# A change to a kernel

A Trainium2 kernel in raw Bass. Each change is traced through the code before it is run; then its result is given, and at the end why.

## The inputs

From the reference program:

~~~python
kernel_name = 'mk_seq_preln_d1_jaxref_r2_fae7c4'
~~~

The reference program's inputs, by name, type and shape:

~~~text
L0_attn_x: float32 [8, 2048, 512]
L0_attn_in_proj_w: float32 [512, 1536]
L0_attn_in_proj_b: float32 [1536]
L0_attn_short_w: float32 [512, 1, 3]
L0_attn_short_b: float32 [512]
L0_attn_fw1: float32 [1, 64]
L0_attn_fb1: float32 [64]
L0_attn_fw2: float32 [64, 128]
L0_attn_fb2: float32 [128]
L0_attn_fw3: float32 [128, 1024]
L0_attn_fb3: float32 [1024]
L0_attn_out_w: float32 [512, 512]
L0_attn_out_b: float32 [512]
L0_ffn_W: float32 [32, 512, 512]
L0_ffn_b: float32 [32, 512]
L0_ffn_ids: int32 [8]
L0_ffn_weights: float32 [8]
~~~

## The kernel

This version passes the check below. Parts that the changes do not touch are left out, as marked.

~~~python
from contextlib import ExitStack
import numpy as np
import concourse.bass as bass
from concourse import mybir
F32 = mybir.dt.float32
F32R = mybir.dt.float32r
I32 = mybir.dt.int32
ALU = mybir.AluOpType
ACT = mybir.ActivationFunctionType
P = 128
B = 8
L = 2048
C = 512
CT = C // P
N1H = P
N2 = L // N1H
N = 2 * L
SLOTS = P
ROWS = 2 * SLOTS
KG = 4
GROUPS = SLOTS // KG
GB = B + 1
# ... lines 23 to 28 left out
    n2 = np.arange(N2)[None, :, None]
# ... lines 30 to 33 left out
    s1 = np.zeros((N1H, N2, SLOTS, 2))
    s1[..., 0] = np.cos(ang)
    s1[..., 1] = -np.sin(ang)
# ... lines 37 to 43 left out
    s4 = np.zeros((SLOTS, 2, N2, N1H))
# ... lines 45 to 47 left out
    s4[0, 0] = 1.0 / N
    s4[0, 1] = sign.T / N
# ... lines 50 to 92 left out
        "s1": in_groups(s1.reshape(N1H, N2, ROWS), 2).astype(np.float32),
        "s1x": in_groups(s1x.reshape(1, ROWS), 1).astype(np.float32),
        "s4": in_groups(s4.reshape(ROWS, N2, N1H), 0).astype(np.float32),
# ... lines 96 to 99 left out
    shape = a.shape
    a = a.reshape(shape[:axis] + (GROUPS, KG, 2) + shape[axis + 1:])
    return np.ascontiguousarray(a.swapaxes(axis + 1, axis + 2)).reshape(shape)
def pipelined(eng, outer, tiles, stages):
    fill = max(lag for _, lag in stages)
    def step(i, s, last):
        for stage, lag in stages:
            t = s - lag
            if t >= tiles and not last:
                stage(i + 1, t - tiles)
            elif 0 <= t < tiles:
                stage(i, t)
    for s in range(fill):
        step(0, s, False)
    def one_pass(i, last):
        for s in range(fill, tiles + fill):
            step(i, s, last)
    one_pass(0, False)
    with eng.Fori(1, outer - 1) as i:
        one_pass(i, False)
    one_pass(outer - 1, True)
def old(b, t, n):
    return not (isinstance(b, int) and b * N2 + t < n)
def hyena_adapter_kernel(nc, x, in_w, in_b, short_w, short_b, fw1, fb1, fw2, fb2, fw3, fb3,
# ... lines 124 to 128 left out
    first_v = nc.dram_tensor("first_v", [B, C], F32, kind="Internal").ap()
    edge_f = nc.dram_tensor("edge_f", [2, P, N2 * C], F32, kind="Internal").ap()
    ad_mix = nc.dram_tensor("ad_mix", [P, CT, C], F32, kind="Internal").ap()
    ad_bias = nc.dram_tensor("ad_bias", [P, C], F32, kind="Internal").ap()
    def sem(name):
        return ctx.enter_context(nc.semaphore(name))
    def mm3(pe, out_ps, w_hi, w_lo, d_hi, d_lo, first, last):
# ... lines 136 to 142 stand in the diff
            def ps(name):
# ... lines 144 to 149 stand in the diff
            w2s = sb("w2s", [64, P])
# ... lines 151 to 154 left out
            b3s = sb("b3s", [1, C])
            b3c = sb("b3c", [P, CT])
            tapr = sb("tapr", [P, 3 * C])
# ... lines 158 to 167 stand in the diff
            g_before = sb("g_before", [1, C])
# ... lines 169 to 177 stand in the diff
            pT = [ps("pT0"), ps("pT1")]
            pB = [ps(f"pB{i}") for i in range(4)]
# ... lines 180 to 185 stand in the diff
            h2_ps = sem("p_h2_ps")
            h2_done = sem("p_h2_done")
            sliced = sem("p_sliced")
            H_ps = sem("p_H_ps")
            H_done = sem("p_H_done")
# ... lines 191 to 199 left out
            ht_ps = sem("p_ht_ps")
            ht_done = sem("p_ht_done")
            neg_done = sem("p_neg_done")
            cum_done = sem("p_cum_done")
# ... lines 204 to 209 stand in the diff
                sp.dma_start(w1c[:], fw1.rearrange("a (p b) -> p (a b)", b=1)).then_inc(net_in, 16)
# ... lines 211 to 215 left out
                sp.dma_start(tapr[:], short_w.rearrange("(o c) a w -> o (c a w)", o=1).partition_broadcast(P)).then_inc(taps_in, 16)
                sp.dma_start(s1[:], consts["s1"]).then_inc(mats_in, 16)
                sp.dma_start(s1x[:], consts["s1x"]).then_inc(mats_in, 16)
                with nc.allow_non_contiguous_dma(reason="words of bias and taps by channel, once"):
# ... lines 220 to 257 stand in the diff
                    act.activation(h2[:, 1 + q * C:1 + (q + 1) * C], pA[q % 2][:], ACT.Gelu, bias=b2c[:]).then_inc(h2_done, 1)
                def s1_copy(n2):
                    for j in range(2):
                        act.wait_ge(s1_ps, 2 * n2 + j + 1)
# ... lines 262 to 293 stand in the diff
                pe.wait_ge(h1_done, 1)
                for q in range(TQ):
                    if q >= 2:
                        pe.wait_ge(h2_done, q - 1)
# ... lines 298 to 304 stand in the diff
                    for j in range(2):
                        bank = pB[2 * (n2 % 2) + j]
                        if n2 >= 2:
                            pe.wait_ge(s1_out, 2 * (n2 - 1))
                        mm = pe.matmul(bank[:], s1[:, n2, j * P:(j + 1) * P], g[:, n2 % 2, :], start=True, stop=not edge_row)
                        if edge_row:
                            pe.wait_ge(before_done, 1)
                            mm = pe.matmul(bank[:], s1x[:, j * P:(j + 1) * P], g_before[:], start=False, stop=True)
                        mm.then_inc(s1_ps, 1)
                for e in range(N2 + 4):
                    if e < N2 + 2:
# ... lines 316 to 332 stand in the diff
            def _(dve):
                dve.wait_ge(net_in, 16 * 7)
                dve.tensor_copy(w3s[:], w3[:].rearrange("p (c two) -> p c two", two=2)[:, :, 1]).then_inc(sliced, 1)
# ... lines 336 to 350 stand in the diff
                    dve.wait_ge(tap01, n2 + 1)
                    dve.wait_ge(tap2, n2 + 1)
# ... lines 353 to 380 stand in the diff
            rstd = sb("frstd", [P, 2, SUB])
# ... lines 382 to 389 left out
            vh = sb("vh", [P, 2, C], F32R)
# ... lines 391 to 398 stand in the diff
            adb_sum = sb("adb_sum", [P, C])
            wgt = sb("wgt", [P, NIDS])
            idst = sb("idst", [1, NIDS], I32)
            psT = [ps("psT0"), ps("psT1")]
# ... lines 403 to 421 stand in the diff
            mv_done = sem("f_mv_done")
# ... lines 423 to 445 left out
            def group_no(b, t):
# ... lines 447 to 460 stand in the diff
                def load_adapter(b, t):
                    if t != 1:
                        return
                    which = sp.value_load(idst[0:1, b:b + 1] if isinstance(b, int) else idst[0:1, bass.ds(b, 1)],
# ... lines 465 to 501 left out
                for slot in range(2):
                    sp.wait_ge(s_stored[slot], 16 * 2 * B * Q // 2)
                    sp.wait_ge(x2_stored[slot], 16 * B * Q // 2)
# ... lines 505 to 517 stand in the diff
                    if old(b, t, 2):
                        act.wait_ge(t_ps, tile_no(b, t) - 1)
                    op = act.activation(xn[:, t % 2], xg[:, slot, t % SUB], ACT.Identity,
# ... lines 521 to 550 left out
            def _(pool):
                pool.memset(power[:], -0.5).then_inc(power_set, 1)
                pool.memset(eps[:], EPS).then_inc(power_set, 1)
# ... lines 554 to 560 stand in the diff
# ... lines 561 to 571 left out
                    pool.tensor_tensor(shift[:, slot], shift[:, slot], rstd[:, slot], ALU.mult).then_inc(norm_ready, 1)
                def v_low(b, t):
                    pool.wait_ge(v_hi, tile_no(b, t) + 1)
                    pool.tensor_tensor(vl[:, t % 2], v[:, t % 2], vh[:, t % 2].bitcast(F32), ALU.subtract).then_inc(v_lo, 1)
# ... lines 576 to 583 stand in the diff
                        pe.wait_ge(nt_lo, tile_no(b, t) - 1)
                    for kt in range(CT):
                        mm = pe.transpose(psT[t % 2][:, kt * P:(kt + 1) * P], xn[:, t % 2, kt * P:(kt + 1) * P], ident[:])
                    mm.then_inc(t_ps, 1)
# ... lines 588 to 605 left out
                def stage1(b, t):
                    pe.wait_ge(v_lo, tile_no(b, t) + 1)
                    for j in range(2):
                        if old(b, t, 1):
                            pe.wait_ge((s_out0, s_out1)[j], tile_no(b, t))
                        mm = mm3(pe, psS[j][:], s1h[:, t, j * P:(j + 1) * P], s1l[:, t, j * P:(j + 1) * P],
                                 vh[:, t % 2], vl[:, t % 2], True, True)
                        mm.then_inc(s_ps, 1)
# ... lines 614 to 628 stand in the diff
# ... lines 629 to 667 left out
                def s_copy(b, t):
                    slot = (t // SUB) % 2
                    dve.wait_ge(s_ps, 2 * tile_no(b, t) + 2)
                    if t % SUB == 0 and old(b, t, 2 * SUB):
# ... lines 672 to 678 stand in the diff
            def ps(name):
                return st.enter_context(nc.psum_tensor(name, [P, C], F32))
# ... lines 681 to 688 left out
            wo = sb("m_wo", [P, 2, B, C])
# ... lines 690 to 696 stand in the diff
            z_ps = sem("m_z_ps")
            zs_done = sem("m_zs_done")
# ... lines 699 to 702 left out
# ... lines 703 to 708 stand in the diff
            def data_no(i, t):
                return group(i, t) * B + t % GB - 1
# ... lines 711 to 721 left out
            def _(sp):
                sp.dma_start(mats[:], consts["mid"]).then_inc(small_in, 16)
                def load(i, t):
                    if t % GB:
                        return
                    par = t // GB
# ... lines 728 to 734 stand in the diff
                def stage2(i, t):
                    par = t // GB
                    if t % GB == 0:
# ... lines 738 to 748 left out
                def stage3(i, t):
# ... lines 750 to 752 left out
                    k = (t % GB - 1) % 2
                    pe.wait_ge(u_done, n + 1)
                    if not (early(i, t, 1) and t < 3):
# ... lines 756 to 761 stand in the diff
                    if t % GB:
                        return
                    par = t // GB
# ... lines 765 to 787 left out
                def store(i, t):
                    if t % GB != GB - 1:
                        return
                    par = t // GB
# ... lines 792 to 797 stand in the diff
            def _(pool):
                def cross_part(i, t):
                    if t % GB == 0:
# ... lines 801 to 811 left out
            def _(dve):
# ... lines 813 to 823 left out
                def product(i, t):
# ... lines 825 to 830 left out
                    if not (early(i, t, 1) and b < R):
# ... lines 832 to 855 stand in the diff
# ... lines 856 to 873 left out
            psC = [ps("b_psC0"), ps("b_psC1")]
# ... lines 875 to 890 stand in the diff
# ... lines 891 to 912 left out
            block = st.enter_context(nc.Block())
            def no(b, t):
# ... lines 915 to 931 stand in the diff
                    sp.dma_start(fin[:, t % 2], spec3[b].rearrange("(j p n) c -> n p j c", j=2, n=N2)[t]).then_inc(f_in[t % 2], 16)
                def load_gate(b, t):
# ... lines 934 to 936 left out
                def load_x(b, t):
# ... lines 938 to 950 stand in the diff
# ... lines 951 to 953 left out
                    pool.tensor_tensor(r, mv[:, 1:2], eps[:], ALU.add).then_inc(pow_step, 1)
# ... lines 955 to 958 left out
                    pool.tensor_tensor(m, m, r, ALU.mult).then_inc(norm_ready, 1)
                def correct(b, t):
# ... lines 961 to 966 stand in the diff
                                       v0b.to_broadcast([P, CT, P]), ALU.mult).then_inc(corr_step, 1)
                    pool.wait_ge(corr_step, no(b, t) + 1)
                    pool.tensor_tensor(corr[:, t % 2], corr[:, t % 2], edge[:, 1, t], ALU.add).then_inc(corr_done, 1)
                def bias_y(b, t):
# ... lines 971 to 973 left out
                    pool.tensor_tensor(yb[:, t % D], y[:, t % 2], bfr[:], ALU.add).then_inc(yb_done, 1)
# ... lines 975 to 985 stand in the diff
                        act.wait_ge(o_ps, no(b, t) - 1)
                    act.activation(oh[:, t % 2], o[:], ACT.Copy).then_inc(o_hi, 1)
# ... lines 988 to 1001 left out
                pipelined(act, B, N2, [(o_high, 1), (z_high, 3), (norm, 2), (store, 6)])
                for i in range(D):
# ... lines 1004 to 1016 stand in the diff
                        pe.wait_ge(a_done, no(b, t) - 1)
                    for ct in range(CT):
# ... lines 1019 to 1037 left out
                def adapt(b, t):
# ... lines 1039 to 1041 left out
                    for ct in range(CT):
                        mm = mm3(pe, psF[t % 2][:], zh[:, t % 2, ct * P:(ct + 1) * P], zl[:, t % 2, ct * P:(ct + 1) * P],
                                 wfh[:, ct], wfl[:, ct], ct == 0, ct == CT - 1)
                    mm.then_inc(ff_ps, 1)
# ... lines 1046 to 1056 stand in the diff
                def gate(b, t):
                    dve.wait_ge(corr_done, no(b, t) + 1)
                    dve.wait_ge(c_ps, no(b, t) + 1)
                    dve.tensor_tensor(corr[:, t % 2], psC[t % 2][:], corr[:, t % 2], ALU.add).then_inc(a_done, 1)
# ... lines 1061 to 1086 left out
                def finish(b, t):
                    dve.wait_ge(ff_ps, no(b, t) + 1)
                    dve.wait_ge(yb_done, no(b, t) + 1)
                    if old(b, t, D):
# ... lines 1091 to 1100 stand in the diff
def kernel(**inputs):
# ... lines 1102 to 1104 left out
    arrays, args, consts = {}, [], {}
    for name in _INS:
        a = np.ascontiguousarray(inputs[name])
        arrays[f"in_{name}_dram"] = a
        args.append(nc.dram_tensor(f"in_{name}_dram", a.shape, mybir.dt.from_np(a.dtype), kind="ExternalInput").ap())
# ... lines 1110 to 1112 left out
        consts[name] = nc.dram_tensor(f"const_{name}_dram", a.shape, mybir.dt.from_np(a.dtype), kind="ExternalInput").ap()
# ... lines 1114 to 1117 left out
~~~

## The check

Each version is built for the chip and then run in the instruction-level simulator with its race detector on. The run must end, and the outputs must be finite and agree with the reference within bounds. A version can fail by a data race, a semaphore race, a deadlock, NaN or inf, wrong values, a read of memory that it has not written, or a refusal by the build. The simulator fills memory that was never written with NaN and refuses most reads of bytes that still belong to an earlier tile.

## Change 1, to the kernel above

~~~diff
--- before.py
+++ after.py
@@ -136,7 +136,7 @@
         pe.matmul(out_ps, w_hi, d_hi, start=first, stop=False)
         pe.matmul(out_ps, w_hi, d_lo, start=False, stop=False)
         return pe.matmul(out_ps, w_lo, d_hi, start=False, stop=last)
-    def prep():
+    def prep(fc):
         with ExitStack() as st:
             def sb(name, shape, dt=F32):
                 return st.enter_context(nc.sbuf_tensor(name, shape, dt))
@@ -144,6 +144,8 @@
                 return st.enter_context(nc.psum_tensor(name, [P, C], F32))
             LP = L + 2
             TQ = L // C
+            HIGH_AT = (8, 10, 14, 17)
+            LOW_AT = (7, 9, 13, 15)
             pos = sb("pos", [64, L])
             w1c = sb("w1c", [64, 1])
             b1c = sb("b1c", [64, 1])
@@ -158,10 +160,12 @@
             tapc = sb("tapc", [P, CT, 3])
             minus_w2 = sb("minus_w2", [P, CT])
             sbc = sb("sbc", [P, CT])
-            h1 = sb("h1", [64, L])
+            h1 = pos
             h2 = sb("h2", [P, LP])
-            inside = sb("inside", [1, LP])
-            H = sb("H", [P, N2 + 2, C])
+            inside = sb("inside", [1, 3, P])
+            HR = 4
+            H = sb("H", [P, HR, C])
+            wraw = sb("wraw", [P, 2, 3 * C])
             g = sb("g", [P, 2, C])
             gx = sb("gx", [P, 2, C])
             gy = sb("gy", [P, 2, C])
@@ -169,9 +173,8 @@
             s1 = sb("ps1", [P, N2, ROWS])
             s1x = sb("ps1x", [1, ROWS])
             s1o = sb("s1o", [P, 2, 2, C])
-            ht = sb("ht", [P, L + 1])
+            ht = sb("ht", [P, 2, L + 1])
             cum = sb("cum", [P, L])
-            ones = sb("ones", [P, L])
             edge = sb("edge", [P, N2, P])
             edge2 = sb("edge2", [P, N2, P])
             pA = [ps("pA0"), ps("pA1")]
@@ -180,6 +183,12 @@
             net_in = sem("p_net_in")
             taps_in = sem("p_taps_in")
             mats_in = sem("p_mats_in")
+            w_in = [sem(f"p_w_in{i}") for i in range(2)]
+            w_high = sem("p_w_high")
+            w_low = sem("p_w_low")
+            s1_high = sem("p_s1_high")
+            s1_low = sem("p_s1_low")
+            consts_in = sem("p_consts_in")
             cols_in = sem("p_cols_in")
             zeroed = sem("p_zeroed")
             h1_done = sem("p_h1_done")
@@ -204,6 +213,10 @@
             edge_done = sem("p_edge_done")
             edge_stored = sem("p_edge_stored")
             block = st.enter_context(nc.Block())
+            def store_edges(pool, ct):
+                pool.wait_ge(edge_done, 2 * ct + 2)
+                for q, buf in ((0, edge), (1, edge2)):
+                    pool.dma_start(edge_f[q].rearrange("p (n c r) -> c p n r", n=N2, c=CT)[ct], buf[:]).then_inc(edge_stored, 16)
             @block.sync
             def _(sp):
                 sp.dma_start(pos[:], consts["pos"].partition_broadcast(64)).then_inc(net_in, 16)
@@ -220,38 +233,48 @@
                     sp.dma_start(b3c[:], fb3.rearrange("(c p two) -> p c two", p=P, two=2)[:, :, 1]).then_inc(cols_in, 16)
                     sp.dma_start(tapc[:], short_w.rearrange("(c p) a w -> p c (a w)", p=P)).then_inc(cols_in, 16)
                     sp.dma_start(sbc[:], short_b.rearrange("(c p) -> p c", p=P)).then_inc(cols_in, 16)
+                with nc.allow_non_contiguous_dma(reason="512 words of bias, once"):
+                    sp.dma_start(fc["bgc"][:], in_b.rearrange("(c p w) -> p c w", p=P, w=3)[:, :, 2]).then_inc(consts_in, 16)
+                sp.dma_start(fc["bv3"][:], in_b.rearrange("(a c) -> a c", a=1).partition_broadcast(P)).then_inc(consts_in, 16)
+                sp.dma_start(fc["ident"][:], consts["ident"]).then_inc(consts_in, 16)
+                for kt in range(2):
+                    sp.dma_start(wraw[:, kt], in_w[kt * P:(kt + 1) * P, :]).then_inc(w_in[kt], 16)
                 for n2 in range(N2):
                     sp.wait_ge(s1_out, 2 * n2 + 2)
                     for j in range(2):
                         sp.dma_start(spec1[B].rearrange("(j p n) c -> n p j c", j=2, n=N2)[n2][:, j, :],
                                      s1o[:, n2 % 2, j, :]).then_inc(s1_stored[n2 % 2], 16)
+                    if n2 in (7, 9):
+                        kt = 2 + (7, 9).index(n2)
+                        sp.wait_ge(w_low, 2 * (kt - 1))
+                        sp.dma_start(wraw[:, kt % 2], in_w[kt * P:(kt + 1) * P, :]).then_inc(w_in[kt % 2], 16)
                 for i in range(2):
                     sp.wait_ge(s1_stored[i], 16 * N2)
-                for ct in range(CT):
-                    sp.wait_ge(edge_done, 2 * ct + 2)
-                    for q, buf in ((0, edge), (1, edge2)):
-                        sp.dma_start(edge_f[q].rearrange("p (n c r) -> c p n r", n=N2, c=CT)[ct], buf[:]).then_inc(edge_stored, 16)
-                sp.wait_ge(edge_stored, 32 * CT)
+                sp.wait_ge(consts_in, 48)
             @block.gpsimd
             def _(pool):
                 pool.memset(inside[:], 1.0).then_inc(zeroed, 1)
                 pool.memset(h2[:, 0:1], 0.0).then_inc(zeroed, 1)
                 pool.memset(h2[:, LP - 1:LP], 0.0).then_inc(zeroed, 1)
-                pool.memset(ht[:, L:L + 1], 0.0).then_inc(zeroed, 1)
-                pool.memset(ones[:], 1.0).then_inc(zeroed, 1)
-                pool.wait_ge(zeroed, 5)
-                pool.memset(inside[:, 0:1], 0.0).then_inc(zeroed, 1)
-                pool.memset(inside[:, LP - 1:LP], 0.0).then_inc(zeroed, 1)
+                pool.memset(ht[:, :, L:L + 1], 0.0).then_inc(zeroed, 1)
+                pool.wait_ge(zeroed, 4)
+                pool.memset(inside[:, 0, 0:1], 0.0).then_inc(zeroed, 1)
+                pool.memset(inside[:, 1, P - 1:P], 0.0).then_inc(zeroed, 1)
                 tap = tapr[:].rearrange("p (c w) -> p w c", w=3)
                 pool.wait_ge(taps_in, 16)
                 for n2 in range(N2):
                     pool.wait_ge(H_done, n2 + 3)
                     if n2 >= 2:
                         pool.wait_ge(g_done, n2 - 1)
-                    pool.tensor_tensor(gy[:, n2 % 2], H[:, n2 + 2], tap[:, 2], ALU.mult).then_inc(tap2, 1)
+                    pool.tensor_tensor(gy[:, n2 % 2], H[:, (n2 + 2) % HR], tap[:, 2], ALU.mult).then_inc(tap2, 1)
+                    if n2 >= 4 and n2 % 4 == 0:
+                        store_edges(pool, n2 // 4 - 1)
+                store_edges(pool, CT - 1)
+                pool.wait_ge(edge_stored, 32 * CT)
             @block.scalar
             def _(act):
                 act.wait_ge(net_in, 16 * 7)
+                act.wait_ge(mats_in, 32)
                 act.activation(h1[:], pos[:], ACT.Gelu, bias=b1c[:], scale=w1c[:]).then_inc(h1_done, 1)
                 for q in range(TQ):
                     act.wait_ge(h2_ps, q + 1)
@@ -262,32 +285,51 @@
                         if n2 >= 2:
                             act.wait_ge(s1_stored[n2 % 2], 32 * (n2 // 2))
                         act.activation(s1o[:, n2 % 2, j, :], pB[2 * (n2 % 2) + j][:], ACT.Copy).then_inc(s1_out, 1)
+                def ht_copy(n):
+                    ct, q = n // TQ, n % TQ
+                    act.wait_ge(ht_ps, n + 1)
+                    if q == 0 and ct >= 2:
+                        act.wait_ge(cum_done, ct - 1)
+                    act.activation(ht[:, ct % 2, q * C:(q + 1) * C], pT[q % 2][:], ACT.Identity,
+                                   bias=b3c[:, ct:ct + 1]).then_inc(ht_done, 1)
+                def edges(ct, which):
+                    if which == 0:
+                        act.wait_ge(ht_done, (ct + 1) * TQ)
+                        act.wait_ge(zeroed, 6)
+                        if ct >= 1:
+                            act.wait_ge(edge_stored, 32 * ct)
+                        act.activation(edge[:], ht[:, ct % 2, 1:L + 1].rearrange("p (r n) -> p n r", n=N2), ACT.Copy,
+                                       scale=minus_w2[:, ct:ct + 1]).then_inc(edge_done, 1)
+                        return
+                    act.wait_ge(cum_done, ct + 1)
+                    act.activation(edge2[:], cum[:].rearrange("p (r n) -> p n r", n=N2), ACT.Copy,
+                                   scale=sbc[:, ct:ct + 1]).then_inc(edge_done, 1)
+                act.wait_ge(cols_in, 48)
+                act.activation(minus_w2[:], tapc[:, :, 2], ACT.Copy, scale=-1.0).then_inc(neg_done, 1)
+                act.wait_ge(neg_done, 1)
                 for e in range(N2 + 4):
                     if e < N2 + 2:
                         act.wait_ge(H_ps, e + 1)
-                        act.activation(H[:, e, :], pA[e % 2][:], ACT.Copy).then_inc(H_done, 1)
+                        if e >= HR:
+                            act.wait_ge(g_done, e - HR + 1)
+                        act.activation(H[:, e % HR, :], pA[e % 2][:], ACT.Copy).then_inc(H_done, 1)
                     if e >= 4:
                         s1_copy(e - 4)
-                act.wait_ge(cols_in, 48)
-                act.activation(minus_w2[:], tapc[:, :, 2], ACT.Copy, scale=-1.0).then_inc(neg_done, 1)
-                act.wait_ge(neg_done, 1)
-                for ct in range(CT):
-                    if ct >= 1:
-                        act.wait_ge(cum_done, ct)
-                        act.wait_ge(edge_done, 2 * ct)
-                    for q in range(TQ):
-                        act.wait_ge(ht_ps, ct * TQ + q + 1)
-                        act.activation(ht[:, q * C:(q + 1) * C], pT[q % 2][:], ACT.Identity,
-                                       bias=b3c[:, ct:ct + 1]).then_inc(ht_done, 1)
-                    act.wait_ge(ht_done, (ct + 1) * TQ)
-                    act.wait_ge(zeroed, 7)
-                    if ct >= 1:
-                        act.wait_ge(edge_stored, 32 * ct)
-                    act.activation(edge[:], ht[:, 1:L + 1].rearrange("p (r n) -> p n r", n=N2), ACT.Copy,
-                                   scale=minus_w2[:, ct:ct + 1]).then_inc(edge_done, 1)
-                    act.wait_ge(cum_done, ct + 1)
-                    act.activation(edge2[:], cum[:].rearrange("p (r n) -> p n r", n=N2), ACT.Copy,
-                                   scale=sbc[:, ct:ct + 1]).then_inc(edge_done, 1)
+                    if e < CT * TQ:
+                        ht_copy(e)
+                    if e >= 4 and e % 4 == 0:
+                        edges(e // 4 - 1, 0)
+                    if e >= 5 and e % 4 == 1:
+                        edges(e // 4 - 1, 1)
+                    if e in HIGH_AT:
+                        kt = HIGH_AT.index(e)
+                        rows = wraw[:, kt % 2].rearrange("p (c w) -> p c w", w=3)
+                        act.wait_ge(w_in[kt % 2], 16 * (kt // 2 + 1))
+                        act.activation(fc["wvh"][:, kt], rows[:, :, 0], ACT.Copy).then_inc(w_high, 1)
+                        act.activation(fc["wgh"][:, kt], rows[:, :, 2], ACT.Copy).then_inc(w_high, 1)
+                    if e >= 11 and e % 2 == 1 and e < 19:
+                        part = slice((e - 11) // 2 * (N2 // 4), ((e - 11) // 2 + 1) * (N2 // 4))
+                        act.activation(fc["s1h"][:, part], s1[:, part], ACT.Copy).then_inc(s1_high, 1)
             @block.tensor
             def _(pe):
                 pe.wait_ge(net_in, 16 * 7)
@@ -298,7 +340,7 @@
                     pe.matmul(pA[q % 2][:], w2s[:], h1[:, q * C:(q + 1) * C], start=True, stop=True).then_inc(h2_ps, 1)
                 pe.wait_ge(h2_done, TQ)
                 pe.wait_ge(sliced, 2)
-                pe.wait_ge(zeroed, 7)
+                pe.wait_ge(zeroed, 6)
                 def stage1(n2):
                     edge_row = n2 == N2 - 1
                     pe.wait_ge(g_done, n2 + 1)
@@ -316,17 +358,17 @@
                         if e >= 2:
                             pe.wait_ge(H_done, e - 1)
                         cols = slice(e, e + (N1H - 1) * N2 + 1, N2)
+                        where = 0 if e == 0 else 1 if e == N2 + 1 else 2
                         pe.matmul(pA[e % 2][:], h2[:, cols], w3s[:], start=True, stop=False)
-                        pe.matmul(pA[e % 2][:], inside[:, cols], b3s[:], start=False, stop=True).then_inc(H_ps, 1)
+                        pe.matmul(pA[e % 2][:], inside[:, where], b3s[:], start=False, stop=True).then_inc(H_ps, 1)
                     if e == 4:
                         pe.wait_ge(mats_in, 32)
                     if e >= 4:
                         stage1(e - 4)
-                for ct in range(CT):
-                    for q in range(TQ):
-                        n = ct * TQ + q
-                        if n >= 2:
-                            pe.wait_ge(ht_done, n - 1)
+                    if e < CT * TQ:
+                        ct, q = e // TQ, e % TQ
+                        if e >= 2:
+                            pe.wait_ge(ht_done, e - 1)
                         pe.matmul(pT[q % 2][:], w3s[:, ct * P:(ct + 1) * P], h2[:, 1 + q * C:1 + (q + 1) * C],
                                   start=True, stop=True).then_inc(ht_ps, 1)
             @block.vector
@@ -336,15 +378,29 @@
                 dve.tensor_copy(b3s[:], b3r[:].rearrange("p (c two) -> p c two", two=2)[:, :, 1]).then_inc(sliced, 1)
                 dve.wait_ge(taps_in, 16)
                 tap = tapr[:].rearrange("p (c w) -> p w c", w=3)
+                def running_sum(ct):
+                    dve.wait_ge(ht_done, (ct + 1) * TQ)
+                    if ct >= 1:
+                        dve.wait_ge(edge_done, 2 * ct)
+                    dve.tensor_tensor_scan(cum[:], ht[:, ct % 2, 0:L], ht[:, ct % 2, 0:L], 0.0, ALU.add, ALU.bypass).then_inc(cum_done, 1)
+                def w_lows(kt):
+                    rows = wraw[:, kt % 2].rearrange("p (c w) -> p c w", w=3)
+                    dve.wait_ge(w_high, 2 * kt + 2)
+                    dve.tensor_tensor(fc["wvl"][:, kt], rows[:, :, 0], fc["wvh"][:, kt].bitcast(F32), ALU.subtract).then_inc(w_low, 1)
+                    dve.tensor_tensor(fc["wgl"][:, kt], rows[:, :, 2], fc["wgh"][:, kt].bitcast(F32), ALU.subtract).then_inc(w_low, 1)
+                def s1_lows(k):
+                    part = slice(k * (N2 // 4), (k + 1) * (N2 // 4))
+                    dve.wait_ge(s1_high, k + 1)
+                    dve.tensor_tensor(fc["s1l"][:, part], s1[:, part], fc["s1h"][:, part].bitcast(F32), ALU.subtract).then_inc(s1_low, 1)
                 for n2 in range(N2):
                     k = n2 % 2
                     dve.wait_ge(H_done, n2 + 2)
                     if n2 >= 2:
                         dve.wait_ge(s1_ps, 2 * (n2 - 1))
-                    dve.tensor_tensor(g[:, k], H[:, n2], tap[:, 0], ALU.mult).then_inc(tap0, 1)
+                    dve.tensor_tensor(g[:, k], H[:, n2 % HR], tap[:, 0], ALU.mult).then_inc(tap0, 1)
                     if n2 >= 2:
                         dve.wait_ge(tap01, n2 - 1)
-                    dve.tensor_tensor(gx[:, k], H[:, n2 + 1], tap[:, 1], ALU.mult).then_inc(tap1, 1)
+                    dve.tensor_tensor(gx[:, k], H[:, (n2 + 1) % HR], tap[:, 1], ALU.mult).then_inc(tap1, 1)
                     dve.wait_ge(tap0, n2 + 1)
                     dve.wait_ge(tap1, n2 + 1)
                     dve.tensor_tensor(gx[:, k], g[:, k], gx[:, k], ALU.add).then_inc(tap01, 1)
@@ -353,28 +409,21 @@
                     dve.tensor_tensor(g[:, k], gx[:, k], gy[:, k], ALU.add).then_inc(g_done, 1)
                     if n2 == 0:
                         dve.tensor_tensor(g_before[:], H[0:1, 1, :], tap[0:1, 2, :], ALU.mult).then_inc(before_done, 1)
-                dve.wait_ge(zeroed, 7)
-                for ct in range(CT):
-                    dve.wait_ge(ht_done, (ct + 1) * TQ)
-                    if ct >= 1:
-                        dve.wait_ge(edge_done, 2 * ct)
-                    dve.tensor_tensor_scan(cum[:], ones[:], ht[:, 0:L], 0.0, ALU.mult, ALU.add).then_inc(cum_done, 1)
-    def front():
+                    if n2 >= 3 and n2 % 4 == 3:
+                        running_sum(n2 // 4)
+                    if n2 in LOW_AT:
+                        w_lows(LOW_AT.index(n2))
+                    if n2 >= 9 and n2 % 2 == 1:
+                        s1_lows((n2 - 9) // 2)
+    def front(fc):
         with ExitStack() as st:
             def sb(name, shape, dt=F32):
                 return st.enter_context(nc.sbuf_tensor(name, shape, dt))
             def ps(name):
                 return st.enter_context(nc.psum_tensor(name, [P, C], F32))
-            s1h = sb("s1h", [P, N2, ROWS], F32R)
-            s1l = sb("s1l", [P, N2, ROWS], F32R)
-            wvh = sb("wvh", [P, CT, C], F32R)
-            wvl = sb("wvl", [P, CT, C], F32R)
-            wgh = sb("wgh", [P, CT, C], F32R)
-            wgl = sb("wgl", [P, CT, C], F32R)
-            ident = sb("fident", [P, P])
-            bv3 = sb("bv3", [P, 3 * C])
-            bvr = bv3[:].rearrange("p (c w) -> p w c", w=3)[:, 0, :]
-            bgc = sb("bgc", [P, CT])
+            s1h, s1l, wvh, wvl, wgh, wgl = (fc[k] for k in ("s1h", "s1l", "wvh", "wvl", "wgh", "wgl"))
+            ident, bgc = fc["ident"], fc["bgc"]
+            bvr = fc["bv3"][:].rearrange("p (c w) -> p w c", w=3)[:, 0, :]
             xg = sb("xg", [P, 2, SUB, C])
             stats = sb("fstats", [P, 2, SUB, 6])
             mv = sb("fmv", [P, 2, SUB, 2])
@@ -391,8 +440,6 @@
             vl = sb("vl", [P, 2, C], F32R)
             s1o = sb("fs1o", [P, 2, 2, SUB, C])
             gto = sb("gto", [P, 2, SUB, CT, P])
-            raw = s1o[:].rearrange("p a b c d -> p (a b c d)")[:, 0:CT * 3 * C]
-            raw_s1 = gto[:].rearrange("p a n c r -> p (a n c r)")
             ad_load = sb("ad_load", [P, CT, C])
             ad_sum = sb("ad_sum", [P, CT, C])
             adb_load = sb("adb_load", [P, C])
@@ -403,19 +450,14 @@
             psV = [ps("psV0"), ps("psV1")]
             psS = [ps("psS0"), ps("psS1")]
             psX = [ps("psX0"), ps("psX1")]
-            w_in = sem("f_w_in")
-            s1_in = sem("f_s1_in")
             ids_in = sem("f_ids_in")
             ad_in = sem("f_ad_in")
             ad_clear = sem("f_ad_clear")
             ad_used = sem("f_ad_used")
             ad_stored = sem("f_ad_stored")
-            w_split = sem("f_w_split")
             power_set = sem("f_power_set")
             passed = sem("f_passed")
             passed_sp = sem("f_passed_sp")
-            hi_split = sem("f_hi_split")
-            small_in = sem("f_small_in")
             x_in = [sem(f"f_x_in{i}") for i in range(2)]
             x_free = sem("f_x_free")
             bn_step = sem("f_bn_step")
@@ -447,14 +489,6 @@
                 return b * Q + t // SUB
             @block.sync
             def _(sp):
-                W3 = 3 * C
-                for kt in range(CT):
-                    sp.dma_start(raw[:, kt * W3:(kt + 1) * W3], in_w[kt * P:(kt + 1) * P, :]).then_inc(w_in, 16)
-                sp.dma_start(bv3[:], in_b.rearrange("(a c) -> a c", a=1).partition_broadcast(P)).then_inc(small_in, 16)
-                with nc.allow_non_contiguous_dma(reason="512 words of bias, once"):
-                    sp.dma_start(bgc[:], in_b.rearrange("(c p w) -> p c w", p=P, w=3)[:, :, 2]).then_inc(small_in, 16)
-                sp.dma_start(ident[:], consts["ident"]).then_inc(small_in, 16)
-                sp.dma_start(raw_s1, consts["s1"].rearrange("p n r -> p (n r)")).then_inc(s1_in, 16)
                 sp.dma_start(wgt[:], weights.rearrange("(a n) -> a n", a=1).partition_broadcast(P)).then_inc(ids_in, 16)
                 sp.dma_start(idst[:], ids.rearrange("(a n) -> a n", a=1)).then_inc(ids_in, 16)
                 sp.wait_ge(ids_in, 32)
@@ -505,13 +539,6 @@
                 sp.wait_ge(v0_out, 16 * B)
             @block.scalar
             def _(act):
-                wraw = raw.rearrange("p (k c w) -> p k c w", k=CT, w=3)
-                act.wait_ge(w_in, 16 * CT)
-                act.activation(wvh[:], wraw[:, :, :, 0], ACT.Copy).then_inc(hi_split, 1)
-                act.activation(wgh[:], wraw[:, :, :, 2], ACT.Copy).then_inc(hi_split, 1)
-                act.wait_ge(s1_in, 16)
-                act.activation(s1h[:].rearrange("p n r -> p (n r)"), raw_s1, ACT.Copy).then_inc(hi_split, 1)
-                act.wait_ge(small_in, 48)
                 def norm(b, t):
                     slot = (t // SUB) % 2
                     act.wait_ge(norm_ready, group_no(b, t) + 1)
@@ -554,7 +581,6 @@
                 pool.memset(minus[:], -1.0).then_inc(power_set, 1)
                 pool.memset(ad_sum[:], 0.0).then_inc(ad_clear, 1)
                 pool.memset(adb_sum[:], 0.0).then_inc(ad_clear, 1)
-                pool.wait_ge(w_split, 3)
                 pool.wait_ge(power_set, 3)
                 def scalars(b, t):
                     if t % SUB:
@@ -576,8 +602,6 @@
                 pipelined(pool, B, N2, [(scalars, 0), (v_low, 3)])
             @block.tensor
             def _(pe):
-                pe.wait_ge(w_split, 3)
-                pe.wait_ge(small_in, 48)
                 def turn(b, t):
                     pe.wait_ge(xn_done, tile_no(b, t) + 1)
                     if old(b, t, 2):
@@ -614,15 +638,6 @@
                 pipelined(pe, B, N2, [(turn, 2), (project_v, 3), (project_x2, 6), (stage1, 4)])
             @block.vector
             def _(dve):
-                wraw = raw.rearrange("p (k c w) -> p k c w", k=CT, w=3)
-                dve.wait_ge(hi_split, 2)
-                dve.tensor_tensor(wvl[:], wraw[:, :, :, 0], wvh[:].bitcast(F32), ALU.subtract).then_inc(w_split, 1)
-                dve.tensor_tensor(wgl[:], wraw[:, :, :, 2], wgh[:].bitcast(F32), ALU.subtract).then_inc(w_split, 1)
-                dve.wait_ge(hi_split, 3)
-                dve.tensor_tensor(s1l[:].rearrange("p n r -> p (n r)"), raw_s1,
-                                  s1h[:].rearrange("p n r -> p (n r)").bitcast(F32), ALU.subtract).then_inc(w_split, 1)
-                dve.wait_ge(w_split, 3)
-                dve.wait_ge(small_in, 48)
                 dve.wait_ge(ids_in, 32)
                 dve.sem_inc(x_free, 2)
                 def moments(b, t):
@@ -672,7 +687,7 @@
                         dve.wait_ge(s_stored[slot], 32 * (b * (Q // 2) + t // (2 * SUB)))
                     dve.tensor_copy(s1o[:, slot, 1, t % SUB], psS[1][:]).then_inc(s_out1, 1)
                 pipelined(dve, B, N2, [(nt_low, 2), (v_bias, 3), (moments, 0), (s_copy, 4), (mix, 8)])
-    def middle():
+    def middle(bc):
         with ExitStack() as st:
             def sb(name, shape, dt=F32):
                 return st.enter_context(nc.sbuf_tensor(name, shape, dt))
@@ -690,7 +705,13 @@
             psZ = [ps(f"m_psZ{i}") for i in range(R)]
             psF = [ps("m_psF0"), ps("m_psF1")]
             psW = [ps("m_psW0"), ps("m_psW1")]
+            wraw = sb("m_wraw", [P, CT, C])
+            ad_raw = sb("m_ad_raw", [P, CT, C])
             small_in = sem("m_small_in")
+            consts_in = sem("m_consts_in")
+            turned = sem("m_turned")
+            high = sem("m_high")
+            low = sem("m_low")
             x_in = [sem(f"m_x_in{i}") for i in range(2)]
             f_ps = sem("m_f_ps")
             f_done = sem("m_f_done")
@@ -703,6 +724,7 @@
             w_out = sem("m_w_out")
             stored = [sem(f"m_stored{i}") for i in range(2)]
             block = st.enter_context(nc.Block())
+            CONSTS = 6 + CT
             T = 2 * GB
             def group(i, t):
                 return i * 2 + t // GB
@@ -728,7 +750,20 @@
                     if not early(i, t):
                         sp.wait_ge(z_ps, (group(i, t) - 1) * B)
                     sp.dma_start(xin[:, par], rows_of(spec1, group(i, t))).then_inc(x_in[par], 16)
-                pipelined(sp, GROUPS // 2, T, [(load, 0)])
+                def load_consts(i, t):
+                    if not (isinstance(i, int) and i == 0 and t == GB):
+                        return
+                    sp.dma_start(bc["s4"][:], consts["s4"].rearrange("(j p) n r -> p j n r", p=P)).then_inc(consts_in, 16)
+                    with nc.allow_non_contiguous_dma(reason="4096 words, once"):
+                        for ct in range(CT):
+                            sp.dma_start(bc["v0"][:, ct], first_v.rearrange("b (c p) -> c p b", p=P)[ct]).then_inc(consts_in, 16)
+                    sp.dma_start(bc["bor"][:], out_b.rearrange("(a c) -> a c", a=1).partition_broadcast(P)).then_inc(consts_in, 16)
+                    sp.dma_start(bc["bfr"][:], ad_bias).then_inc(consts_in, 16)
+                    sp.dma_start(bc["ident"][:], consts["ident"]).then_inc(consts_in, 16)
+                    sp.dma_start(wraw[:], out_w.rearrange("(k p) c -> p k c", p=P)).then_inc(consts_in, 16)
+                    sp.dma_start(ad_raw[:], ad_mix).then_inc(consts_in, 16)
+                pipelined(sp, GROUPS // 2, T, [(load, 0), (load_consts, 0)])
+                sp.wait_ge(consts_in, 16 * CONSTS)
             @block.tensor
             def _(pe):
                 pe.wait_ge(small_in, 16)
@@ -756,6 +791,12 @@
                         pe.wait_ge(w_out, n - 1)
                     pe.matmul(psW[k][:], kind(3, i, t), u[:, (t % GB - 1) % R, :], start=True, stop=True).then_inc(w_ps, 1)
                 pipelined(pe, GROUPS // 2, T, [(stage2, 0), (stage3, 4)])
+                pe.wait_ge(consts_in, 16 * CONSTS)
+                pe.wait_ge(zs_done, 2 * GROUPS * B)
+                for d in range(CT):
+                    for ot in range(CT):
+                        mm = pe.transpose(psZ[d][:, ot * P:(ot + 1) * P], ad_raw[:, ot, d * P:(d + 1) * P], bc["ident"][:])
+                    mm.then_inc(turned, 1)
             @block.scalar
             def _(act):
                 def spectrum(i, t):
@@ -792,6 +833,11 @@
                     act.wait_ge(w_out, data_no(i, t) + 1)
                     act.dma_start(rows_of(spec3, group(i, t)), wo[:, par]).then_inc(stored[par], 16)
                 pipelined(act, GROUPS // 2, T, [(spectrum, 0), (out_copy, 4), (swap, 0), (store, 5)])
+                act.wait_ge(consts_in, 16 * CONSTS)
+                act.activation(bc["woh"][:], wraw[:], ACT.Copy).then_inc(high, 1)
+                for d in range(CT):
+                    act.wait_ge(turned, d + 1)
+                    act.activation(bc["wfh"][:, d], psZ[d][:], ACT.Copy).then_inc(high, 1)
                 for par in range(2):
                     act.wait_ge(stored[par], 16 * GROUPS // 2)
             @block.gpsimd
@@ -832,24 +878,20 @@
                         dve.wait_ge(w_ps, n - R + 1)
                     dve.tensor_tensor(u[:, b % R, :], m1[:, b % R, :], m2[:, b % R, :], ALU.add).then_inc(u_done, 1)
                 pipelined(dve, GROUPS // 2, T, [(same_part, 0), (product, 2)])
-    def back():
+                dve.wait_ge(high, 1)
+                dve.tensor_tensor(bc["wol"][:], wraw[:], bc["woh"][:].bitcast(F32), ALU.subtract).then_inc(low, 1)
+                for d in range(CT):
+                    dve.wait_ge(high, d + 2)
+                    dve.tensor_tensor(bc["wfl"][:, d], psZ[d][:], bc["wfh"][:, d].bitcast(F32), ALU.subtract).then_inc(low, 1)
+    def back(bc):
         with ExitStack() as st:
             def sb(name, shape, dt=F32):
                 return st.enter_context(nc.sbuf_tensor(name, shape, dt))
             def ps(name):
                 return st.enter_context(nc.psum_tensor(name, [P, C], F32))
-            s4 = sb("b_s4", [P, 2, N2, P])
-            woh = sb("woh", [P, CT, C], F32R)
-            wol = sb("wol", [P, CT, C], F32R)
-            wfh = sb("wfh", [P, CT, C], F32R)
-            wfl = sb("wfl", [P, CT, C], F32R)
-            raw = sb("b_raw", [P, CT, C])
+            s4, woh, wol, wfh, wfl, v0, bor, bfr, ident = (
+                bc[k] for k in ("s4", "woh", "wol", "wfh", "wfl", "v0", "bor", "bfr", "ident"))
             edge = sb("b_edge", [P, 2, N2, C])
-            v0 = sb("b_v0", [P, CT, B])
-            bor = sb("bor", [P, C])
-            bfr = sb("bfr", [P, C])
-            ident = sb("b_ident", [P, P])
-            ad_raw = sb("b_ad_raw", [P, CT, C])
             D = 4
             fin = sb("b_fin", [P, 2, 2, C])
             gin = sb("b_gin", [P, 2, CT, P])
@@ -875,16 +917,11 @@
             psO = [ps("b_psO0"), ps("b_psO1")]
             psT = [ps("b_psT0"), ps("b_psT1")]
             psF = [ps("b_psF0"), ps("b_psF1")]
-            turned = [psC[0], psC[1], psO[0], psO[1]]
-            small_in = sem("b_small_in")
+            EQ = 4
+            edge_in = [sem(f"b_edge_in{i}") for i in range(N2 // EQ)]
             power_set = sem("b_power_set")
             passed = sem("b_passed")
             passed_pool = sem("b_passed_pool")
-            raw_in = sem("b_raw_in")
-            ad_in = sem("b_ad_in")
-            ad_turned = sem("b_ad_turned")
-            hi_split = sem("b_hi_split")
-            lo_split = sem("b_lo_split")
             f_in = [sem(f"b_f_in{i}") for i in range(2)]
             g_in = [sem(f"b_g_in{i}") for i in range(2)]
             x_in = [sem(f"b_x_in{i}") for i in range(D)]
@@ -915,17 +952,12 @@
                 return b * N2 + t
             @block.sync
             def _(sp):
-                sp.dma_start(s4[:], consts["s4"].rearrange("(j p) n r -> p j n r", p=P)).then_inc(small_in, 16)
-                for q in range(2):
-                    sp.dma_start(edge[:, q], edge_f[q].rearrange("p (n c) -> p n c", n=N2)).then_inc(small_in, 16)
-                with nc.allow_non_contiguous_dma(reason="4096 words, once"):
-                    for ct in range(CT):
-                        sp.dma_start(v0[:, ct], first_v.rearrange("b (c p) -> c p b", p=P)[ct]).then_inc(small_in, 16)
-                sp.dma_start(bor[:], out_b.rearrange("(a c) -> a c", a=1).partition_broadcast(P)).then_inc(small_in, 16)
-                sp.dma_start(bfr[:], ad_bias).then_inc(small_in, 16)
-                sp.dma_start(ident[:], consts["ident"]).then_inc(small_in, 16)
-                sp.dma_start(raw[:], out_w.rearrange("(k p) c -> p k c", p=P)).then_inc(raw_in, 16)
-                sp.dma_start(ad_raw[:], ad_mix).then_inc(ad_in, 16)
+                def load_edges(b, t):
+                    if not (isinstance(b, int) and b == 0) or t % EQ:
+                        return
+                    for q in range(2):
+                        sp.dma_start(edge[:, q, t:t + EQ], edge_f[q].rearrange("p (n c) -> p n c", n=N2)[:, t:t + EQ]).then_inc(
+                            edge_in[t // EQ], 16)
                 def load_conv(b, t):
                     if old(b, t, 2):
                         sp.wait_ge(c_ps, no(b, t) - 1)
@@ -938,13 +970,12 @@
                     if old(b, t, D):
                         sp.wait_ge(y_done, no(b, t) - D + 1)
                     sp.dma_start(xin[:, t % D], x[b].rearrange("(p n) c -> n p c", n=N2)[t]).then_inc(x_in[t % D], 16)
-                pipelined(sp, B, N2, [(load_conv, 0), (load_gate, 0), (load_x, 0)])
+                pipelined(sp, B, N2, [(load_edges, 0), (load_conv, 0), (load_gate, 0), (load_x, 0)])
             @block.gpsimd
             def _(pool):
                 pool.memset(power[:], -0.5).then_inc(power_set, 1)
                 pool.memset(eps[:], EPS).then_inc(power_set, 1)
                 pool.memset(minus[:], -1.0).then_inc(power_set, 1)
-                pool.wait_ge(small_in, 16 * 10)
                 pool.wait_ge(power_set, 3)
                 def scalars(b, t):
                     pool.wait_ge(mv_done, no(b, t) + 1)
@@ -961,6 +992,8 @@
                     if old(b, t, 2):
                         pool.wait_ge(o_done, no(b, t) - 1)
                     pool.sem_inc(passed_pool, 1)
+                    if t % EQ == 0:
+                        pool.wait_ge(edge_in[t // EQ], 32)
                     v0b = v0[:, :, b:b + 1] if isinstance(b, int) else v0[:, :, bass.ds(b, 1)]
                     pool.tensor_tensor(corr[:, t % 2].rearrange("p (c r) -> p c r", c=CT),
                                        edge[:, 0, t].rearrange("p (c r) -> p c r", c=CT),
@@ -975,11 +1008,6 @@
                 pipelined(pool, B, N2, [(correct, 0), (scalars, 2), (bias_y, 2)])
             @block.scalar
             def _(act):
-                act.wait_ge(raw_in, 16)
-                act.activation(woh[:], raw[:], ACT.Copy).then_inc(hi_split, 1)
-                for d in range(CT):
-                    act.wait_ge(ad_turned, d + 1)
-                    act.activation(wfh[:, d], turned[d][:], ACT.Copy).then_inc(hi_split, 1)
                 def o_high(b, t):
                     act.wait_ge(o_done, no(b, t) + 1)
                     if old(b, t, 2):
@@ -1004,13 +1032,6 @@
                     act.wait_ge(out_stored[i], 16 * B * N2 // D)
             @block.tensor
             def _(pe):
-                pe.wait_ge(small_in, 16 * 10)
-                pe.wait_ge(ad_in, 16)
-                for d in range(CT):
-                    for ot in range(CT):
-                        mm = pe.transpose(turned[d][:, ot * P:(ot + 1) * P], ad_raw[:, ot, d * P:(d + 1) * P], ident[:])
-                    mm.then_inc(ad_turned, 1)
-                pe.wait_ge(lo_split, 1 + CT)
                 def conv(b, t):
                     pe.wait_ge(f_in[t % 2], 16 * (b * (N2 // 2) + t // 2 + 1))
                     if old(b, t, 2):
@@ -1046,11 +1067,6 @@
                 pipelined(pe, B, N2, [(conv, 1), (project, 2), (turn, 3), (adapt, 4)])
             @block.vector
             def _(dve):
-                dve.wait_ge(hi_split, 1)
-                dve.tensor_tensor(wol[:], raw[:], woh[:].bitcast(F32), ALU.subtract).then_inc(lo_split, 1)
-                for d in range(CT):
-                    dve.wait_ge(hi_split, d + 2)
-                    dve.tensor_tensor(wfl[:, d], turned[d][:], wfh[:, d].bitcast(F32), ALU.subtract).then_inc(lo_split, 1)
                 def bias_x(b, t):
                     dve.wait_ge(x_in[t % D], 16 * (b * (N2 // D) + t // D + 1))
                     dve.tensor_tensor(xin[:, t % D], xin[:, t % D], bor[:], ALU.add).then_inc(xb_done, 1)
@@ -1091,10 +1107,29 @@
                         dve.wait_ge(out_stored[t % D], 16 * (b * (N2 // D) + t // D))
                     dve.tensor_tensor(res[:, t % D], psF[t % 2][:], yb[:, t % D], ALU.add).then_inc(res_done, 1)
                 pipelined(dve, B, N2, [(finish, 5), (bias_x, 0), (gate, 1), (o_low, 1), (residual, 2), (z_low, 3)])
-    prep()
-    front()
-    middle()
-    back()
+    with ExitStack() as st:
+        def hold(name, shape, dt=F32):
+            return st.enter_context(nc.sbuf_tensor(name, shape, dt))
+        fc = {
+            "s1h": hold("s1h", [P, N2, ROWS], F32R), "s1l": hold("s1l", [P, N2, ROWS], F32R),
+            "wvh": hold("wvh", [P, CT, C], F32R), "wvl": hold("wvl", [P, CT, C], F32R),
+            "wgh": hold("wgh", [P, CT, C], F32R), "wgl": hold("wgl", [P, CT, C], F32R),
+            "ident": hold("fident", [P, P]), "bv3": hold("bv3", [P, 3 * C]), "bgc": hold("bgc", [P, CT]),
+        }
+        prep(fc)
+        front(fc)
+    with ExitStack() as st:
+        def hold(name, shape, dt=F32):
+            return st.enter_context(nc.sbuf_tensor(name, shape, dt))
+        bc = {
+            "s4": hold("b_s4", [P, 2, N2, P]),
+            "woh": hold("woh", [P, CT, C], F32R), "wol": hold("wol", [P, CT, C], F32R),
+            "wfh": hold("wfh", [P, CT, C], F32R), "wfl": hold("wfl", [P, CT, C], F32R),
+            "v0": hold("b_v0", [P, CT, B]), "bor": hold("bor", [P, C]), "bfr": hold("bfr", [P, C]),
+            "ident": hold("b_ident", [P, P]),
+        }
+        middle(bc)
+        back(bc)
 _INS = ['L0_attn_x', 'L0_attn_in_proj_w', 'L0_attn_in_proj_b', 'L0_attn_short_w', 'L0_attn_short_b', 'L0_attn_fw1',
         'L0_attn_fb1', 'L0_attn_fw2', 'L0_attn_fb2', 'L0_attn_fw3', 'L0_attn_fb3', 'L0_attn_out_w', 'L0_attn_out_b',
         'L0_ffn_W', 'L0_ffn_b', 'L0_ffn_ids', 'L0_ffn_weights']
~~~

### Trace

1. Hunks in order.
 - `prep(fc)`: new lists `HIGH_AT`, `LOW_AT`; `h1 = pos`; `inside` is `[1,3,P]`; `H` becomes a ring of `HR = 4`; `wraw` is added; `ht` gets two slots; `ones` goes.
 - New prep semaphores `w_in`, `w_high`, `w_low`, `s1_high`, `s1_low`, `consts_in`. Edge stores move from sync to gpsimd. The `ht`, `edge` and `cum` work moves into the main loops, and the weight and s1 splits come in from front.
 - The scan becomes `ht, ht, ALU.add, ALU.bypass`.
 - `front(fc)`: its loads, splits and waits go.
 - `middle(bc)`: `load_consts`, then transposes into `psZ` and the splits at the end.
 - `back(bc)`: loads and splits go; `edge` loads in quarters on `edge_in`.
 - Bottom: two `hold` scopes.

2. Space in prep, in bytes per partition.
 - fc: s1h and s1l 32768, four weights 32768, ident 512, bv3 6144, bgc 16. Total 72208.
 - prep: pos 8192, tapr 6144, h2 8200, inside 1536, H 8192, wraw 12288, g/gx/gy 12288, g_before 2048, s1 16384, s1x 1024, s1o 8192, ht 16392, cum 8192, edge and edge2 16384, w2s 512, b3s 2048, small columns about 100. The omitted w3, w3s, b3r come to about 10240 by their uses.
 - prep is near 138364, and the sum near 210572. The Trainium skill (SBUF) puts the usable part near 208 KiB = 212992. About 2.4 KB remains, thin but inside.

3. Space in middle. bc is 16384+32768+128+2048+2048+512 = 53888; `wraw` and `ad_raw` add 16384. Visible or implied: xin 36864, wo 32768, and u, m1, m2 at R=4, 24576. Is `mats` large? `s1` carries an `n2` axis, so the twiddle sits in stage 1 and the middle matrices need few variants. The exact size is left out; the sizes listed here leave about 48 KB for it and whatever else is left out.

4. H ring. Row r is last read by `tap0` at n2=r. ACT at e waits `g_done >= e-3`, so n2=e-4 has finished. e=4 waits 1, e=10 waits 7, e=17 waits 14. The gpsimd read of row n2+2 feeds `tap2`, hence `g_done`. `g_before` reads row 1, which e=5 overwrites after `g_done >= 2`; that increment is on a later DVE instruction, and the DVE is strict FIFO. Closed.

5. `inside`. e=0 uses row 0, with a zero at p=0. e=17 has last column 17+2032=2049=LP-1, and row 1 has its zero at p=127. Others use the all-one row 2. `zeroed` counts 4+2=6, as waited.

6. Does the interleaving close a cycle?
 - First trips: at e=4 ACT needs `g_done` 1, then `edges(0,0)` needs `ht_done` 4. At e=5 it copies row 5 (`H_done` 6), then `edges(0,1)` waits `cum_done` 1. DVE n2=3 needs gpsimd's tap2, which waits `H_done` 6: already issued. s1_ps 4 comes from PE e=5. Proceeds.
 - e=8: row 8 needs `g_done` 5; `edges(1,0)` needs `edge_stored` 32, from gpsimd n2=4, which waits `edge_done` 2 (e=5). Then `w_high` reaches 2 and frees `w_lows(0)` at n2=7.
 - e=9: `edges(1,1)` needs `cum_done` 2; `running_sum(1)` precedes `w_lows(0)` at n2=7. e=10 gives `w_high` 4 for n2=9; e=11 gives `s1_high` 1.
 - e=13: `cum_done` 3 is at n2=11, before `s1_lows(1)`, whose `s1_high` 2 comes at the end of e=13. Row 13 gives `H_done` 14, enough for tap2 at n2=11.
 - e=16 needs `g_done` 13 and `edge_stored` 96 (gpsimd n2=12, `edge_done` 6 from e=13). e=17: row 17 gives `H_done` 18, so n2=15 finishes; `cum_done` 4, then `w_high` 8 and `s1_high` 4 release the last lows. No cycle.

7. `wraw` reuse. Sync after n2=7 waits `w_low` 2, both lows of kt=0; after n2=9 waits 4. ACT waits `w_in[kt%2]` 16, then 32, one DMA in flight per slot. ACT's e=14 needs kt=2, issued once `s1_out` is 16 (e=11). Its last use, kt=3 at e=17, follows sync n2=9, whose `s1_out` 20 is e=13. Closed.

8. `ht` slots. ACT at e=8 rewrites slot 0 after `cum_done` 1, so the scan has read it. `edges(0,0)` read it on ACT at e=4, and the old `edge_done` wait is gone. Is that ordered? It is a write after a read on one engine, and the skill gives ScalarE a strict FIFO; its warning concerns a same-engine read after write. The older write is covered, since `edges` waited `ht_done`. How the detector treats this pair is not printed; a small residue stays.

9. Scan: (ht + state), bypass keeps the first result, so the running sum matches ones*state + ht. Column L is not read, so the dropped `zeroed` wait is harmless on DVE; `edges` keeps `zeroed` 6 for that column.

10. Edge stores. `store_edges(ct)` waits 2ct+2; ACT waits 32*ct before rewriting `edge`, and `edge2` follows in order. Calls are at n2=4, 8, 12 and after: ct=0..3. The final wait is 128. `edge_f` is complete before the block ends.

11. `h1 = pos` is written in place, same shape and index, and PE waits `h1_done`. ACT waits `mats_in` 32 before reading s1 for `s1h`. `consts_in` 48 matches three DMAs.

12. Front reads fc tiles whose last lows (`s1_low`, half of `w_low`) nobody waits for. The block boundary must order them. Its behaviour is not printed; phases in the starting code also hand over SBUF there, yet mostly behind final waits, so this is a second residue.

13. Middle. `load_consts` fires once, i=0 int, t=9. DMAs: s4, four v0, bor, bfr, ident, wraw, ad_raw = 10 = `CONSTS`. `psZ` has R banks; 2+2 others leave R ≤ 4, and `psZ[d]` needs 4. Does PE overwrite a bank still being read? The last stage3 waited `u_done` for every tile, which follows the products, and `zs_done` 512 covers the swap. Whether the swap increments twice per tile is left out; swapping two partition halves fits. ACT reads bank d after `turned` d+1, DVE after `high` d+2, so the two never meet in a bank.

14. Back. `load_edges` at b=0, t=0,4,8,12 puts 32 on each `edge_in`; gpsimd waits 32 at t%4==0, and t+1..t+3 follow. conv at t=2 needs `a_done` 1, which needs only quarter 0. v0, bor, bfr, ident, s4 landed before middle ended, since sync waits 160. Semaphores grow by 15-11=4.

15. Weighing: no certain fault was found. The riskiest new access is the H ring rewrite, closed by `act.wait_ge(g_done, e - HR + 1)`. Remaining risks include the block hand-over of the lows, the thin prep space and the unseen `zs_done` count. The forecast is a pass.

Verdict before the run: it passes the check (chance of passing: 80 in 100).

### Result

The version passed the check.

## Why change 1 passed

A near version deadlocked:

~~~text
DeadlockException: Deadlock detected!
simulate(): machine quiescent with 27 timeline(s) still parked — deadlock:
  Core 0: ACT waits for SP, SP waits for DVE, DVE waits for PL, PL waits for ACT.
  The program has branches, so an instruction said to be still to come may never run.
  Core 0: ACT is stuck at I-254 (Activation, kernel.py:283): p_s1_stored0 (Sem126) is 0 and must be >= 32. SP I-75 (DMACopy, kernel.py:245) would add 16, but comes 2 instructions after I-71, where SP is stuck; 15 more instructions would add to it.
[cut]
~~~

From that version to this one (the hunks that bear on the fault; 3 others are left out):

~~~diff
--- before.py
+++ after.py
@@ -236,8 +238,6 @@
                 sp.dma_start(fc["bv3"][:], in_b.rearrange("(a c) -> a c", a=1).partition_broadcast(P)).then_inc(consts_in, 16)
                 sp.dma_start(fc["ident"][:], consts["ident"]).then_inc(consts_in, 16)
-                for kt in range(CT):
-                    if kt >= 2:
-                        sp.wait_ge(w_low, 2 * (kt - 1))
-                    sp.dma_start(wraw[:, kt % 2], in_w[kt * P:(kt + 1) * P, :]).then_inc(w_in[kt % 2], 16)
+                for kt in range(2):
+                    sp.dma_start(wraw[:, kt], in_w[kt * P:(kt + 1) * P, :]).then_inc(w_in[kt], 16)
                 for n2 in range(N2):
                     sp.wait_ge(s1_out, 2 * n2 + 2)
@@ -245,4 +245,8 @@
                         sp.dma_start(spec1[B].rearrange("(j p n) c -> n p j c", j=2, n=N2)[n2][:, j, :],
                                      s1o[:, n2 % 2, j, :]).then_inc(s1_stored[n2 % 2], 16)
+                    if n2 in (7, 9):
+                        kt = 2 + (7, 9).index(n2)
+                        sp.wait_ge(w_low, 2 * (kt - 1))
+                        sp.dma_start(wraw[:, kt % 2], in_w[kt * P:(kt + 1) * P, :]).then_inc(w_in[kt % 2], 16)
                 for i in range(2):
                     sp.wait_ge(s1_stored[i], 16 * N2)
@@ -264,6 +268,6 @@
                         pool.wait_ge(g_done, n2 - 1)
                     pool.tensor_tensor(gy[:, n2 % 2], H[:, (n2 + 2) % HR], tap[:, 2], ALU.mult).then_inc(tap2, 1)
-                    if n2 >= 7 and (n2 - 7) % 4 == 0:
-                        store_edges(pool, (n2 - 7) // 4)
+                    if n2 >= 4 and n2 % 4 == 0:
+                        store_edges(pool, n2 // 4 - 1)
                 store_edges(pool, CT - 1)
                 pool.wait_ge(edge_stored, 32 * CT)
~~~

The tightest place is the ring of waits between ACT, sync, DVE and gpsimd in prep. `s1_copy(2)` at e=6 waits `s1_stored[0]` for 32, which only sync's store for n2=0 can give.

In the near version sync first ran a loop over all `kt`. At kt=2 it stood at `sp.wait_ge(w_low, 2 * (kt - 1))`, value 2, before any store. The message has SP waiting for DVE, which fits `w_low`; where the near version calls `w_lows` is not printed (`w_lows(0)` is at n2=7 in the passing one). DVE had likely stopped at n2=5 for `tap2`, and gpsimd n2=5 waits `H_done` 8, while ACT at e=6 had given 7. That is the message's ring: ACT, SP, DVE, PL, ACT, with `p_s1_stored0` at 0.

Now only kt=0 and 1 load early. The block under `if n2 in (7, 9):` comes after the n2=7 and n2=9 stores. Sync gets there once `s1_out` is 16 (ACT e=11), and `w_low` 2 needs `w_high` 2 from e=8 and DVE at the end of n2=7, whose `tap2` needs `H_done` 10 from e=9; both come before e=11.

A second ring would have stood behind it (not run, and if the near version's ACT trips match the passing ones): `edges(1, 0)` at e=8 waits `edge_stored` 32, but the old store sat at gpsimd n2=7, behind `H_done` 10 from e=9. `if n2 >= 4 and n2 % 4 == 0:` puts it behind `H_done` 7.

The rule, from code and message: a wait must not stand ahead of its own queue's work that its producer needs.

On a chip. No chip run of this version is shown, and a pass in the simulator leaves that open.

The trace in hindsight. The forecast was right. Step 6 decided it, with step 7: together they check the main waits at selected trips between e=4 and e=17 and place sync's `w_low` waits after n2=7 and n2=9; their counts recompute. They skip e=6 and never name ACT's `s1_stored` wait in `s1_copy`, the wait at which the near version stopped; here it holds at e=6 because the stores for n2=0 to 7 precede sync's first `w_low` wait. Steps 2 and 3 rested on left-out sizes, and step 3 guessed that `mats` is small; the build settles that both phases fit. Step 12's hand-over of the last lows and step 8's dropped `edge_done` wait raised no race in this run, which settles the checker only. Step 13's `zs_done` count of 512 rested on a left-out swap; the run ended, so it is reachable.

To carry over. When loads or stores with waits are woven into an existing pipeline, check for each wait what its queue still owes to the engines that must satisfy it, at the exact trip of each.
